# A change to a kernel

A Trainium2 kernel in raw Bass. Each change is traced through the code before it is run; then its result is given, and at the end why.

## The inputs

From the reference program:

~~~python
kernel_name = 'mk_vit_tower_d1_tok_img768_r4_1b4a77'
~~~

The reference program's inputs, by name, type and shape:

~~~text
x: float32 [32, 3, 96, 96]
L0_tok_W_repr: float32 [5, 3]
L0_tok_b_repr: float32 [5]
L0_tok_W_proj: float32 [5, 192, 256]
L0_tok_b_proj: float32 [5, 192]
L0_attn_W_qkv: float32 [2304, 192]
L0_attn_W_out: float32 [192, 768]
L0_ffn_gate_w: float32 [192, 8]
L0_ffn_gate_b: float32 [8]
L0_ffn_w1: float32 [8, 192, 768]
L0_ffn_b1: float32 [8, 768]
L0_ffn_w2: float32 [8, 768, 192]
L0_ffn_b2: float32 [8, 192]
~~~

## The kernel

This version passes the check below. Parts that the changes do not touch are left out, as marked.

~~~python
from contextlib import ExitStack
import numpy as np
import concourse.bass as bass
from concourse import mybir
ALU = mybir.AluOpType
ACT = mybir.ActivationFunctionType
AX = mybir.AxisListType
F32 = mybir.dt.float32
F32R = mybir.dt.float32r
BF16 = mybir.dt.bfloat16
FP16 = mybir.dt.float16
U32 = mybir.dt.uint32
I32 = mybir.dt.int32
IMAGES, CHANNELS, SIDE, PATCH = 32, 3, 96, 16
GRID = SIDE // PATCH
PER_IMAGE = GRID * GRID
TOKENS = IMAGES * PER_IMAGE
REPR, D = 5, 192
HEADS, DH = 12, 64
HD = HEADS * DH
EXPERTS, FF = 8, 768
P = 128
NB = 4
BT = TOKENS // NB
TT = 96
NT = BT // TT
KX = CHANNELS * PATCH * PATCH // P
DA, DB = 128, 64
PAIRS = HEADS // 2
GROUP = 2
GT = GROUP * PER_IMAGE
NU = BT // GT
HALF = 64
SPAN = HALF + PER_IMAGE
WIDTH = HEADS * PER_IMAGE
PADDED = GROUP * NU * HALF
EPS = 1e-5
LOGIT_SCALE = 8.0
MASKED = -1.0e30
SLOT = 128
FFT = (TOKENS + EXPERTS * (SLOT - 1)) // SLOT
FCH = FF // P
UP = FF + FF // 2 + FCH
SPARE_ROW = TOKENS
FULL = TOKENS // SLOT
WQ_PIECES = [slice(0, HD + 2 * P), slice(HD + 2 * P, 3 * HD)]
ACC = [0, 1, 2, 3]
SIDE_BANKS, TR_BANK, SMALL_BANK = (4, 5), 6, 7
IDS_BANK, FX_BANKS, Y_BANKS = 4, (7, 4), (5, 6)
QK = [("q", 0), ("k", 0), ("q", 1), ("k", 1)] + [("q", c) for c in range(2, PAIRS)] + [("k", c) for c in range(2, PAIRS)]
QK_FIRST = 8
VALUES = [("v", g, f) for g in range(NU) for f in range(2)]
OPENING = [("bias",)] + [("tok", t) for t in range(NT)] + [("xt", t) for t in range(NT)] + QK + VALUES
MIDDLE = ([("tok", t) for t in range(NT)] + [("xt", t) for t in range(NT)] + [("o", 0), ("o", 1)]
          + QK[0:2] + [("gt", 0)] + QK[2:3] + [("o", 2)] + QK[3:5] + [("gt", 1)] + QK[5:8] + [("gt", 2)] + QK[8:]
          + VALUES)
FINAL = [("o", 0), ("gt", 0), ("o", 1), ("o", 2), ("gt", 1), ("gt", 2)]
assert len(MIDDLE) % len(ACC) == 0
def product(key, b, opening=False):
    if opening:
        n, blocks = OPENING.index(key), 0
    elif isinstance(b, int) and b == NB - 1:
        n, blocks = len(OPENING) + FINAL.index(key), b
    else:
        n, blocks = len(OPENING) + MIDDLE.index(key), b
    return n % len(ACC), n // len(ACC) + blocks * (len(MIDDLE) // len(ACC))
def pieces(t):
    found, tok, end = [], t * TT, (t + 1) * TT
    while tok < end:
        image, at = divmod(tok, PER_IMAGE)
        whole = (end - tok) // PER_IMAGE if at == 0 else 0
        images, n = (whole, PER_IMAGE) if whole else (1, min(PER_IMAGE - at, end - tok))
        found.append((tok - t * TT, images, n, image * HALF + at))
        tok += images * n
    return found
PIECES = [pieces(t) for t in range(NT)]
def build(nc, xT, w_proj, reps, b_proj, w_qkv, w_out, gate_w, gate_b, w1_b1, w2, b2, out):
    table = nc.dram_tensor("token_table", [TOKENS + 1, 2 * D], F32, kind="Internal").ap()
    with ExitStack() as ctx:
        def sb(name, shape, dt=F32):
            return ctx.enter_context(nc.sbuf_tensor(name, shape, dt))
        def sb_shared(*tensors):
            handles = []
            for i, (name, shape, dt) in enumerate(tensors):
                if i < len(tensors) - 1:
                    with nc.sbuf_tensor(name, shape, dt) as t:
                        handles.append(t)
                else:
                    handles.append(sb(name, shape, dt))
            return handles
        def sem(name):
            return ctx.enter_context(nc.semaphore(name))
        psum = ctx.enter_context(nc.psum_tensor("psum", [P, 8, 512], F32))
# ... lines 94 to 118 left out
        before = sb("before", [TT, TT], BF16)
        all1 = sb("all1", [TT, TT], BF16)
        minus_half = sb("minus_half", [TT, 1])
        iota_i = sb("iota_i", [TT, SLOT], I32)
        iota = sb("iota", [TT, SLOT])
        left_i = sb("left_i", [TT, NT], I32)
        left = sb("left", [TT, NT])
        bounds = sb("bounds", [TT, FULL + 1])
        xb = sb("xb", [P, KX, BT])
# ... lines 128 to 134 left out
        kT = kT2[:, 0, :, :]
        probs = kT2[0:SPAN, 1, :, :].rearrange("p k n -> p (k n)").rearrange("p (s n) -> p s n", s=NU)
        wp = late[:, 0:2 * REPR * D].rearrange("p (h r e) -> p h r e", h=2, r=REPR)
        oT = sb("oT", [P, PAIRS, BT])
        top = sb("top", [SPAN, 2, HEADS])
        total = sb("total", [SPAN, 2, HEADS])
        share = sb("share", [SPAN, 2, HEADS])
        rows = sb("rows", [TT, NT, 2 * D])
        xn = rows[:, :, D:2 * D]
        xn2A = sb("xn2A", [DA, BT])
        xn2B = sb("xn2B", [DB + 1, BT])
        stats = sb("stats", [TT, 2, NT, 6])
        mv = sb("mv", [TT, 2, NT, 2])
        veps = sb("veps", [TT, 2, NT])
        rstd = sb("rstd", [TT, 2, NT])
        lg = sb("lg", [TT, NT, EXPERTS])
        lgmax = sb("lgmax", [TT, NT, 8])
        lgidx = sb("lgidx", [TT, NT, 8], U32)
        chosen = sb("chosen", [TT, NT])
        onehot = sb("onehot", [TT, NT, EXPERTS], BF16)
        onehots = sb("onehots", [TT, NB * NT, EXPERTS], BF16)
        place = sb("place", [TT, NT, EXPERTS])
        rank = sb("rank", [TT, NT])
        over = sb("over", [TT, NT, FULL])
        nth = sb("nth", [TT, NB * NT])
        slot_f = sb("slot_f", [TT, NT])
        at_slot = sb("at_slot", [TT, NB * NT, SLOT], FP16)
        filled = sb("filled", [TT, EXPERTS])
        steps9 = sb("steps9", [TT, EXPERTS, FULL])
        ntile = sb("ntile", [TT, EXPERTS])
        tend = sb("tend", [TT, EXPERTS])
        first = sb("first", [TT, EXPERTS])
        firsts = sb("firsts", [TT, NB * NT, EXPERTS])
        tile_f = sb("tile_f", [TT, NB * NT])
        in_tile = sb("in_tile", [TT, NB * NT, FFT], FP16)
        grid = sb("grid", [1, FFT, EXPERTS])
        te = sb("te", [1, FFT])
        tile_expert = sb("tile_expert", [1, FFT], I32)
        ids = sb("ids", [SLOT, FFT], U32)
        zeros = sb("zeros", [1, 2 * D])
        xbf = xb[:, :, :].rearrange("p k n -> p (k n)")
# ... lines 176 to 196 left out
        free = [sem(f"acc_free{i}") for i in ACC]
        sc_full, sc_free = sem("sc_full"), sem("sc_free")
        tr_full, tr_free = sem("tr_full"), sem("tr_free")
        av_full, av_free = sem("av_full"), sem("av_free")
        small_full, small_free = sem("small_full"), sem("small_free")
        exp_ready = sem("exp_ready")
        probs_ready = sem("probs_ready")
        ln_stats = sem("ln_stats")
        ln_rstd = sem("ln_rstd")
        xn_ready = sem("xn_ready")
        xn_hi_ready = sem("xn_hi_ready")
        rows_ready = sem("rows_ready")
        hres_ready = sem("hres_ready")
        onehot_ready = sem("onehot_ready")
        rows_sent = sem("rows_sent")
        in_tile_ready = sem("in_tile_ready")
        ids_full, ids_ready = sem("ids_full"), sem("ids_ready")
        dve_step = sem("dve_step")
        pool_step = sem("pool_step")
        waited = {"dve": sem("dve_waited"), "pool": sem("pool_waited")}
        ident_ready = sem("ident_ready")
        consts_ready = sem("consts_ready")
        weff_ready = [sem(f"weff_ready{c}") for c in range(CHANNELS)]
        scaled = sem("scaled")
        tiles_ready = sem("tiles_ready")
        xg_here = [sem(f"xg_here{i}") for i in range(4)]
        fxt_full, fx_ready = sem("fxt_full"), sem("fx_ready")
        w1_ready, up_full, hid_ready = sem("w1_ready"), sem("up_full"), sem("hid_ready")
        down_full, y_ready = sem("down_full"), sem("y_ready")
        res_ready = sem("res_ready")
        yo_free = sem("yo_free")
        out_sent = [sem(f"out_sent{i}") for i in range(4)]
        def acc(bank):
            return psum[:, ACC[bank], :]
        def taken(eng, slot):
            bank, before_it = slot
            eng.wait_ge(free[bank], before_it + 1)
        def all_taken(eng, keys, b, opening=False, following=None):
            last = {}
            for key in keys:
                last[product(key, b, opening)[0]] = product(key, b, opening)
            for bank, slot in last.items():
                if following is None or bank != following[0]:
                    taken(eng, slot)
        def complete(eng, slot):
            bank, before_it = slot
            eng.wait_ge(full[bank], before_it + 1)
        def in_images(w, at, images, n):
            if images == 1:
                return w[:, at:at + n]
            return w[:, at:at + images * HALF].rearrange("p (i n) -> p i n", i=images)[:, :, 0:n]
        def in_tile_of(src, col, images, n):
            a = src[:, col:col + images * n]
            return a if images == 1 else a.rearrange("p (i n) -> p i n", i=images)
        def tokens_of(w):
            return w.rearrange("p (i n) -> p i n", n=HALF)[:, :, 0:PER_IMAGE]
        def passed(name, eng):
            eng.sem_inc(waited[name], 1)
        block = ctx.enter_context(nc.Block())
# ... lines 256 to 271 left out
            def load_x(b):
                sp.wait_ge(xn_ready, NT * b)
                sp.dma_start(xb[:, :, :], xT[b]).then_inc(x_here, 16)
# ... lines 275 to 277 left out
            def send_rows(b):
                sp.wait_ge(rows_ready, NT * b + NT + 1)
                sp.dma_start(table[b * BT:(b + 1) * BT, :].rearrange("(t p) d -> p t d", p=TT),
                             rows[:, :, :]).then_inc(rows_sent, 16)
# ... lines 282 to 289 left out
        def _(pe):
            def into(slot):
                bank, before_it = slot
                pe.wait_ge(free[bank], before_it)
                return acc(bank)
            def tokens(t, slot):
                dst = into(slot)
                for k in range(KX):
                    mm = pe.matmul(dst[0:TT, 0:D], xb[:, k, t * TT:(t + 1) * TT], weff[:, k // 2, k % 2, :],
                                   start=(k == 0), stop=(k == KX - 1))
                mm.then_inc(full[slot[0]], 1)
            def turn_xn(t, slot, ready, src, col):
                dst = into(slot)
                pe.wait_ge(*ready)
                pe.transpose(dst[0:DA, 0:TT], src[:, t, col:col + DA], ident[0:TT, 0:TT])
                pe.transpose(dst[0:DB, TT:2 * TT], src[:, t, col + DA:col + D],
                             ident[0:TT, 0:TT]).then_inc(full[slot[0]], 1)
            def split_product(dst, parts):
                for i, (lhsT, rhs) in enumerate(parts):
                    mm = pe.matmul(dst, lhsT, rhs, start=(i == 0), stop=(i == len(parts) - 1))
                return mm
            def heads(which, c, slot):
                dst = into(slot)
                col = (0 if which == "q" else HD) + c * P
                cs = slice(col, col + P)
                split_product(dst[:, 0:BT], [
                    (wqA_hi[:, cs], tokens_of(xnA_hi)), (wqA_hi[:, cs], tokens_of(xnA_lo)), (wqA_lo[:, cs], tokens_of(xnA_hi)),
                    (wqB[:, cs], tokens_of(xnB)), (wqB[:, cs], tokens_of(xnB_lo2))]).then_inc(full[slot[0]], 1)
            def values(g, f, slot):
                dst = into(slot)
                col = 2 * HD + f * (HD // 2)
                cs = slice(col, col + HD // 2)
                images = slice(g * GROUP * HALF, g * GROUP * HALF + SPAN)
                split_product(dst[0:SPAN, 0:HD // 2], [
                    (xnA_hi[:, images], wqA_hi[:, cs]), (xnA_lo[:, images], wqA_hi[:, cs]),
                    (xnA_hi[:, images], wqA_lo[:, cs]), (xnB[:, images], wqB[:, cs]),
                    (xnB_lo2[:, images], wqB[:, cs])]).then_inc(full[slot[0]], 1)
            def scores(g, b):
                pe.wait_ge(sc_free, NU * b + g + 1)
                for c in range(PAIRS):
                    for i in range(GROUP):
                        t0 = g * GT + i * PER_IMAGE
                        for k in range(2):
                            heads_ = slice(DH * k, DH * (k + 1))
                            mm = pe.matmul(psum[HALF * i:HALF * i + PER_IMAGE, SIDE_BANKS[k],
                                                c * PER_IMAGE:(c + 1) * PER_IMAGE],
                                           qT[heads_, c, t0:t0 + PER_IMAGE], kT[heads_, c, t0:t0 + PER_IMAGE],
                                           start=True, stop=True)
                mm.then_inc(sc_full, 1)
            def turn_probs(g, b):
                pe.wait_ge(probs_ready, NU * b + g + 1)
                pe.wait_ge(tr_free, NU * b + g + 1)
                for j in range(HEADS):
                    for i in range(GROUP):
                        image = slice(HALF * i, HALF * i + PER_IMAGE)
                        cols = slice(j * PER_IMAGE, (j + 1) * PER_IMAGE)
                        mm = pe.matmul(psum[image, TR_BANK, cols], probs[image, g, cols], ident[image, image],
                                       start=True, stop=True)
                mm.then_inc(tr_full, 1)
            def attend(g, b):
                pe.wait_ge(tr_free, NU * b + g + 2)
                pe.wait_ge(av_free, NU * b + g + 1)
                for c in range(PAIRS):
                    for k in range(2):
                        col, j = (2 * c + k) * DH, k * PAIRS + c
                        for i in range(GROUP):
                            image = slice(HALF * i, HALF * i + PER_IMAGE)
                            at = (PAIRS + c) * PER_IMAGE
                            mm = pe.matmul(psum[DH * k:DH * (k + 1), SIDE_BANKS[i], at:at + PER_IMAGE],
                                           v[image, g, col:col + DH],
                                           probsT[image, g % 2, j * PER_IMAGE:(j + 1) * PER_IMAGE],
                                           start=True, stop=True)
                mm.then_inc(av_full, 1)
            def project(t, slot, b):
                dst = into(slot)
                pe.wait_ge(av_free, NU * b + (TT * (t + 1) - 1) // GT + 2)
                for c in range(PAIRS):
                    mm = pe.matmul(dst[0:TT, 0:D], oT[:, c, t * TT:(t + 1) * TT], wo[:, c, :],
                                   start=(c == 0), stop=(c == PAIRS - 1))
                mm.then_inc(full[slot[0]], 1)
            def gate(b, t0=0, t1=NT):
                dst = psum[:, SMALL_BANK, :]
                if t0 == 0:
                    pe.wait_ge(small_free, 2 * b + 1)
                for t in range(t0, t1):
                    taken(pe, product(("gt", t), b))
                    pe.matmul(dst[0:TT, t * EXPERTS:(t + 1) * EXPERTS], xn2A[:, t * TT:(t + 1) * TT], gwA[:, :],
                              start=True, stop=False)
                    mm = pe.matmul(dst[0:TT, t * EXPERTS:(t + 1) * EXPERTS], xn2B[:, t * TT:(t + 1) * TT], gwB[:, :],
                                   start=False, stop=True)
                if t1 == NT:
                    mm.then_inc(small_full, 1)
            def ranks(b):
                pe.wait_ge(small_free, 2 * b + 2)
                pe.wait_ge(onehot_ready, b + 1)
                dst = psum[:, SMALL_BANK, :]
                for t in range(NT):
                    col = t * EXPERTS
                    for e in range(t):
                        pe.matmul(dst[0:TT, col:col + EXPERTS], all1[:, :], onehot[:, e, :],
                                  start=(e == 0), stop=False)
                    pe.matmul(dst[0:TT, col:col + EXPERTS], before[:, :], onehot[:, t, :], start=(t == 0), stop=True)
                col = NT * EXPERTS
                for t in range(NT):
                    mm = pe.matmul(dst[0:TT, col:col + EXPERTS], all1[:, :], onehot[:, t, :],
                                   start=(t == 0), stop=(t == NT - 1))
                mm.then_inc(small_full, 1)
            def keep_clock(n, bank):
                for _ in range(n):
                    pe.transpose(psum[:, bank, 0:P], ident[:, :], ident[:, :])
            pe.wait_ge(ident_ready, 1)
            keep_clock(32, SMALL_BANK)
            pe.wait_ge(wp_here, 32)
            slot = product(("bias",), 0, opening=True)
            dst = into(slot)
            for r in range(REPR):
                for i in range(2):
                    pe.matmul(dst[0:TT, 0:D], br[:, r:r + 1].to_broadcast([P, TT]), wp[:, i, r, :],
                              start=(r == 0 and i == 0), stop=False)
            pe.wait_ge(br_here, 16)
            pe.matmul(dst[0:TT, 0:D], ones[0:REPR, :], bp[:, :], start=False, stop=True).then_inc(full[slot[0]], 1)
            pe.wait_ge(x_here, 16)
            order = [0, 2, 1]
            for c in order:
                pe.wait_ge(weff_ready[c], 1)
                for t in range(NT):
                    slot = product(("tok", t), 0, opening=True)
                    dst = into(slot) if c == order[0] else acc(slot[0])
                    for i in range(2):
                        mm = pe.matmul(dst[0:TT, 0:D], xb[:, 2 * c + i, t * TT:(t + 1) * TT], weff[:, c, i, :],
                                       start=(c == order[0] and i == 0), stop=(c == order[-1] and i == 1))
                    if c == order[-1]:
                        mm.then_inc(full[slot[0]], 1)
            for t in range(NT):
                turn_xn(t, product(("xt", t), 0, opening=True), (xn_ready, t + 1), xn, 0)
# ... lines 425 to 441 left out
                def project_to(t):
                    project(t, product(("o", t), b), b)
                def turn_rows(t):
                    turn_xn(t, product(("gt", t), b), (rows_ready, NT * b + t + 2), rows, D)
                def next_values(*which):
                    for g, f in which:
                        values(g, f, product(("v", g, f), b))
                def products(*keys):
                    for key in keys:
                        heads(*key, product(key, b))
                def attend_next(g):
                    turn_probs(g + 1, b)
                    attend(g, b)
# ... lines 455 to 472 left out
                def turn_tokens(t):
                    turn_xn(t, product(("xt", t), b), (xn_ready, NT * b + NT + t + 1), xn, 0)
# ... lines 475 to 517 left out
            def turn_x(r, i):
                j = r * 4 + i
                dst = psum[:, FX_BANKS[i % 2], :]
                pe.wait_ge(xg_here[i % 4], r * 16 + 16 * (i // 4 + 1))
                pe.wait_ge(fx_ready, j)
                pe.transpose(dst[0:DA, 0:SLOT], xg[i % 4][:, D:D + DA], ident[:, :])
                pe.transpose(dst[0:DB, SLOT:2 * SLOT], xg[i % 4][:, D + DA:2 * D], ident[:, :]).then_inc(fxt_full, 1)
            def up(r, i):
                j, p2 = r * 4 + i, i % 2
# ... lines 527 to 529 left out
                for c in range(0, FCH, 2):
                    at = c // 2 * P
                    for k in range(2):
                        pe.matmul(psum[:, 2 * p2 + k, at:at + SLOT], wA[:, (c + k) * P:(c + k + 1) * P], fxA[p2],
                                  start=True, stop=False)
                    for k in range(2):
                        rows_ = slice(DB * k, DB * (k + 1))
                        mm = pe.matmul(psum[:, 2 * p2 + k, at:at + SLOT], wB[rows_, at:at + P], fxB[p2][rows_, :],
                                       start=False, stop=True)
                mm.then_inc(up_full, 1)
            def down(r, i):
                j = r * 4 + i
                e = pe.value_load(tile_expert[0:1, bass.ds(j, 1)], min_val=0, max_val=EXPERTS - 1)
                pe.wait_ge(y_ready, j)
                for c in range(FCH):
                    if c % 2 == 0:
                        pe.wait_ge(hid_ready, FCH // 2 * j + c // 2 + 2)
                    mm = pe.matmul(psum[:, Y_BANKS[i % 2], 0:D], hidT[i % 2][:, c * P:(c + 1) * P],
                                   w2s[:, bass.ds(e, 1), c, :], start=(c == 0), stop=(c == FCH - 1))
                mm.then_inc(down_full, 1)
            keep_clock(24, TR_BANK)
            pe.wait_ge(in_tile_ready, 1)
            for i in range(NB * NT):
                mm = pe.matmul(psum[:, IDS_BANK, 0:FFT], at_slot[:, i, :], in_tile[:, i, :],
                               start=(i == 0), stop=(i == NB * NT - 1))
            mm.then_inc(ids_full, 1)
            pe.wait_ge(tiles_ready, 1)
            pe.wait_ge(w2_here, 16)
            keep_clock(16, TR_BANK)
            turn_x(0, 0)
            turn_x(0, 1)
            up(0, 0)
            def four_tiles(r, last):
                for i in range(4):
                    if not last or i < 3:
                        up(r, i + 1)
                    if not last or i < 2:
                        turn_x(r, i + 2)
                    down(r, i)
            with pe.Fori(0, FFT // 4 - 1) as r:
                four_tiles(r, False)
            four_tiles(FFT // 4 - 1, True)
        @block.scalar
        def _(act):
# ... lines 574 to 589 left out
            def take_xn_hi(t, slot):
                complete(act, slot)
                src = acc(slot[0])
                for col, images, n, at in PIECES[t]:
                    act.copy(in_images(xnA_hi, at, images, n), in_tile_of(src, col, images, n))
                    for i in range(2):
                        cp = act.copy(in_images(xnB[i * DB:(i + 1) * DB, :], at, images, n),
                                      in_tile_of(src[0:DB, :], TT + col, images, n))
                cp.then_inc(xn_hi_ready, 1)
            def take_q(c, slot):
                complete(act, slot)
                act.copy(qT[:, c, :], acc(slot[0])[:, 0:BT]).then_inc(free[slot[0]], 1)
            def take_k(c, slot):
                complete(act, slot)
                act.copy(kT[:, c, :], acc(slot[0])[:, 0:BT]).then_inc(free[slot[0]], 1)
            def exponentials(g, b):
                act.wait_ge(sc_free, NU * b + g + 2)
                act.activation(probs[:, g, :], probs[:, g, :], ACT.Exp, scale=LOGIT_SCALE).then_inc(exp_ready, 1)
            def take(w, c, slot):
                (take_q if w == "q" else take_k)(c, slot)
            def take_v(g, f, slot):
                complete(act, slot)
                act.copy(v[0:SPAN, g, f * (HD // 2):(f + 1) * (HD // 2)],
                         acc(slot[0])[0:SPAN, 0:HD // 2]).then_inc(free[slot[0]], 1)
            def take_probs(g, b):
                act.wait_ge(tr_full, NU * b + g + 1)
                act.copy(probsT[:, g % 2, :], psum[0:SPAN, TR_BANK, 0:WIDTH]).then_inc(tr_free, 1)
            def take_attended(g, b):
                act.wait_ge(av_full, NU * b + g + 1)
                src = psum[:, SIDE_BANKS[0]:SIDE_BANKS[1] + 1, WIDTH // 2:WIDTH]
                act.copy(oT[:, :, g * GT:(g + 1) * GT].rearrange("p c (i n) -> p i c n", i=GROUP),
                         src.rearrange("p i (c n) -> p i c n", c=PAIRS)).then_inc(av_free, 1)
# ... lines 622 to 631 left out
            def body(b, last):
                def next_values(*which):
                    for g, f in which:
                        take_v(g, f, product(("v", g, f), b))
                def take_rows(t):
                    slot = product(("gt", t), b)
                    complete(act, slot)
                    act.copy(xn2A[:, t * TT:(t + 1) * TT], acc(slot[0])[:, 0:TT])
                    act.copy(xn2B[0:DB, t * TT:(t + 1) * TT],
                             acc(slot[0])[0:DB, TT:2 * TT]).then_inc(free[slot[0]], 1)
                def heads(*keys):
                    for key in keys:
                        take(*key, product(key, b))
                if last:
                    for g in range(2):
                        take_probs(g + 1, b)
                        take_attended(g, b)
                    take_probs(3, b)
                    take_attended(2, b)
                    take_rows(0)
                    take_attended(3, b)
                    take_rows(1)
                    act.wait_ge(rows_ready, NT * b + NT + 1)
                    act.dma_start(table[b * BT:(b + 1) * BT, :].rearrange("(t p) d -> p t d", p=TT),
                                  rows[:, :, :]).then_inc(rows_sent, 16)
                    take_rows(2)
                    return
                for g in range(3):
                    take_probs(g + 1, b)
                    take_attended(g, b)
                    take_xn_hi(g, product(("xt", g), b))
                take_attended(3, b)
                heads(*QK[0:2])
                take_rows(0)
                heads(*QK[2:5])
                take_rows(1)
                heads(*QK[5:8])
                take_rows(2)
                heads(*QK[8:])
                next_values((0, 0), (0, 1))
                exponentials(0, b + 1)
                next_values((1, 0), (1, 1))
                exponentials(1, b + 1)
                next_values((2, 0), (2, 1))
                exponentials(2, b + 1)
                next_values((3, 0))
                take_probs(0, b + 1)
                next_values((3, 1))
                exponentials(3, b + 1)
# ... lines 681 to 686 left out
            def take_w1(r, i):
                e = act.value_load(tile_expert[0:1, bass.ds(r * 4 + i, 1)], min_val=0, max_val=EXPERTS - 1)
                act.copy(w1_tile[i % 4], w1s[:, bass.ds(e, 1), :].rearrange("p o f -> p (o f)")).then_inc(w1_ready, 1)
            def gelu(r, i):
                j, p2 = r * 4 + i, i % 2
                act.wait_ge(up_full, j + 1)
                for c in range(FCH):
                    ge = act.activation(hidT[p2][:, c * P:(c + 1) * P],
                                        psum[:, 2 * p2 + c % 2, c // 2 * P:(c // 2 + 1) * P], ACT.Gelu,
                                        bias=w1_tile[i][:, UP - FCH + c:UP - FCH + c + 1])
                    if c % 2:
                        ge.then_inc(hid_ready, 1)
            for i in range(3):
                take_w1(0, i)
            def four_tiles(r, last):
                for i in range(4):
                    gelu(r, i)
                    if not last or i < 1:
                        act.wait_ge(hid_ready, FCH // 2 * (r * 4 + i) + 1)
                        take_w1(r, i + 3)
# ... lines 707 to 710 left out
        def _(dve):
            steps = [0]
            def own(ins):
                ins.then_inc(dve_step, 1)
                steps[0] += 1
                dve.wait_ge(dve_step, steps[0])
            def layernorm_stats(src, kind, t):
                own(dve.bn_stats(stats[:, kind, t, :], src))
                passed("dve", dve)
                dve.bn_aggr(mv[:, kind, t, :], stats[:, kind, t, :]).then_inc(ln_stats, 1)
            def layernorm(dst, src, kind, t, n_before):
                dve.wait_ge(ln_rstd, n_before + 1)
                return dve.tensor_scalar(dst, src, mv[:, kind, t, 0:1], rstd[:, kind, t:t + 1],
                                         ALU.subtract, ALU.mult)
            def take_tokens(t, slot):
                complete(dve, slot)
                dve.tensor_tensor(h[:, t, :], acc(slot[0])[0:TT, 0:D], bias[:, :], ALU.add).then_inc(free[slot[0]], 1)
                taken(dve, slot)
                layernorm_stats(h[:, t, :], 0, t)
            def take_xn_lo(t, slot, n_before):
                dve.wait_ge(xn_hi_ready, n_before + 1)
                src = acc(slot[0])
                for col, images, n, at in PIECES[t]:
                    dve.tensor_tensor(in_images(xnA_lo, at, images, n), in_tile_of(src, col, images, n),
                                      in_images(xnA_hi, at, images, n), ALU.subtract)
                    ins = dve.tensor_tensor(in_images(xnB_lo, at, images, n),
                                            in_tile_of(src[0:DB, :], TT + col, images, n),
                                            in_images(xnB[0:DB, :], at, images, n), ALU.subtract)
                ins.then_inc(free[slot[0]], 1)
            def split_wqA(i):
                cols = WQ_PIECES[i]
                dve.wait_ge(wq_hi_ready, 2 * i + 1)
                dve.tensor_tensor(wqA_lo[:, cols], wqA_in[:, cols], wqA_hi[:, cols], ALU.subtract).then_inc(wq_split, 1)
            def split_wqB(i):
                cols = WQ_PIECES[i]
                dve.wait_ge(wq_hi_ready, 2 * i + 2)
                dve.tensor_tensor(wqB[DB:2 * DB, cols], wqB_in[0:DB, cols], wqB[0:DB, cols],
                                  ALU.subtract).then_inc(wq_split, 1)
            def over_sides(a):
                return a.rearrange("p (k c) -> p k c", k=2)
            def soften(g, b):
                dve.wait_ge(sc_full, NU * b + g + 1)
                sc = psum[0:SPAN, SIDE_BANKS[0]:SIDE_BANKS[1] + 1, 0:WIDTH // 2].rearrange("p k (c n) -> p k c n", c=PAIRS)
                most = over_sides(top[:, g % 2, :])
                own(dve.tensor_reduce(most, sc, AX.X, ALU.max))
                dve.tensor_tensor(probs[:, g, :].rearrange("p (k c n) -> p k c n", k=2, c=PAIRS), sc,
                                  most.unsqueeze(3).to_broadcast([SPAN, 2, PAIRS, PER_IMAGE]),
                                  ALU.subtract).then_inc(sc_free, 1)
            def normalise(g, b):
                dve.wait_ge(exp_ready, NU * b + g + 1)
                ex = probs[:, g, :].rearrange("p (h n) -> p h n", h=HEADS)
                own(dve.tensor_reduce(total[:, g % 2, :], ex, AX.X, ALU.add))
                own(dve.reciprocal(share[:, g % 2, :], total[:, g % 2, :]))
                dve.tensor_tensor(ex, ex, share[:, g % 2, :].unsqueeze(2).to_broadcast([SPAN, HEADS, PER_IMAGE]),
                                  ALU.mult).then_inc(probs_ready, 1)
            dve.sem_inc(small_free, 1)
            dve.sem_inc(rows_ready, 1)
# ... lines 768 to 773 left out
            dve.memset(xn_hi[:, :, :].bitcast(F32), 0.0)
            dve.memset(psum[:, SIDE_BANKS[0]:TR_BANK + 1, :], 0.0).then_inc(sc_free, 1)
            dve.wait_ge(wp_here, 32)
            for c in range(CHANNELS - 1):
                for r in range(REPR):
# ... lines 779 to 781 left out
                    else:
# ... lines 783 to 786 left out
                        else:
                            ins.then_inc(weff_ready[c], 1)
            split_wqA(0)
            taken(dve, product(("bias",), 0, opening=True))
# ... lines 791 to 802 left out
            dve.memset(filled[:, :], 0.0)
            own(dve.tensor_copy(left[:, :], left_i[:, :]))
            def soften_all(b):
                soften(0, b)
                normalise(0, b)
                soften(1, b)
                soften(2, b)
                normalise(1, b)
                normalise(2, b)
                soften(3, b)
            soften_all(0)
            def body(b, last):
                lns = NT + b * 2 * NT
                after = lns + (0 if last else NT)
                def take_o(t):
                    slot = product(("o", t), b)
                    complete(dve, slot)
                    dve.tensor_tensor(rows[:, t, 0:D], acc(slot[0])[0:TT, 0:D], hres[:, t, :],
                                      ALU.add).then_inc(free[slot[0]], 1)
                    taken(dve, slot)
                    layernorm_stats(rows[:, t, 0:D], 1, t)
                def finish_row(t):
                    layernorm(rows[:, t, D:2 * D], rows[:, t, 0:D], 1, t, after + t).then_inc(rows_ready, 1)
                def choose_experts():
                    dve.wait_ge(small_full, 2 * b + 1)
                    dve.tensor_copy(lg[:, :, :].rearrange("p t e -> p (t e)"),
                                    psum[0:TT, SMALL_BANK, 0:NT * EXPERTS]).then_inc(small_free, 1)
                    dve.wait_ge(small_free, 2 * b + 2)
                    passed("dve", dve)
                    for t in range(NT):
                        ins = dve.max(lgmax[:, t, :], lg[:, t, :])
                    own(ins)
                    passed("dve", dve)
                    for t in range(NT):
                        ins = dve.max_index(lgidx[:, t, :], lgmax[:, t, :], lg[:, t, :])
                    own(ins)
                    own(dve.tensor_copy(chosen[:, :], lgidx[:, :, 0]))
                    dve.tensor_tensor(onehot[:, :, :], iota[:, 0:EXPERTS].unsqueeze(1).to_broadcast([TT, NT, EXPERTS]),
                                      chosen[:, :].unsqueeze(2).to_broadcast([TT, NT, EXPERTS]),
                                      ALU.is_equal).then_inc(onehot_ready, 1)
                def rank_tokens(b):
                    dve.wait_ge(small_full, 2 * b + 2)
                    rk = psum[:, SMALL_BANK, :]
                    own(dve.tensor_tensor(place[:, :, :], rk[0:TT, 0:NT * EXPERTS].rearrange("p (t e) -> p t e", t=NT),
                                          filled[:, :].unsqueeze(1).to_broadcast([TT, NT, EXPERTS]), ALU.add))
                    dve.tensor_tensor(filled[:, :], rk[0:TT, NT * EXPERTS:(NT + 1) * EXPERTS], filled[:, :],
                                      ALU.add).then_inc(small_free, 1)
                    own(dve.tensor_tensor(place[:, :, :], place[:, :, :], onehot[:, :, :], ALU.mult))
                    own(dve.tensor_reduce(rank[:, :], place[:, :, :], AX.X, ALU.add))
                    own(dve.tensor_tensor(over[:, :, :], rank[:, :].unsqueeze(2).to_broadcast([TT, NT, FULL]),
                                          bounds[:, 1:FULL + 1].unsqueeze(1).to_broadcast([TT, NT, FULL]), ALU.is_ge))
                    tiles = slice(b * NT, (b + 1) * NT)
                    own(dve.tensor_reduce(nth[:, tiles], over[:, :, :], AX.X, ALU.add))
                    own(dve.scalar_tensor_tensor(slot_f[:, :], nth[:, tiles], -float(SLOT), rank[:, :], ALU.mult, ALU.add))
                    for t in range(NT):
                        ins = dve.tensor_scalar(at_slot[:, b * NT + t, :],
                                                iota[:, :], slot_f[:, t:t + 1], left[:, t:t + 1], ALU.is_equal, ALU.mult)
                    own(ins)
                    dve.tensor_copy(onehots[:, tiles, :], onehot[:, :, :])
                    own(dve.tensor_scalar(left[:, :], left[:, :], -float(BT), None, ALU.add))
                if last:
                    normalise(3, b)
                    rank_tokens(b - 1)
                    dve.wait_ge(hres_ready, NB)
                    dve.wait_ge(rows_sent, 16 * b + 16)
                    for t in range(NT):
                        take_o(t)
                        finish_row(t)
                    choose_experts()
                    rank_tokens(b)
                    return
                dve.wait_ge(hres_ready, b + 1)
                take_tokens(0, product(("tok", 0), b))
                normalise(3, b)
# ... lines 877 to 903 left out
            dve.tensor_tensor(in_tile[:, :, :], iota[:, 0:FFT].unsqueeze(1).to_broadcast([TT, NB * NT, FFT]),
                              tile_f[:, :].unsqueeze(2).to_broadcast([TT, NB * NT, FFT]),
                              ALU.is_equal).then_inc(in_tile_ready, 1)
            own(dve.tensor_tensor(grid[:, :, :], tend[0:1, :].unsqueeze(1).to_broadcast([1, FFT, EXPERTS]),
                                  iota[0:1, 0:FFT].unsqueeze(2).to_broadcast([1, FFT, EXPERTS]), ALU.is_le))
            own(dve.tensor_reduce(te[:, :], grid[:, :, :], AX.X, ALU.add))
            dve.wait_ge(ids_full, 1)
            dve.tensor_scalar(ids[:, :], psum[:, IDS_BANK, 0:FFT], -1.0, float(TOKENS), ALU.mult,
                              ALU.add).then_inc(ids_ready, 1)
            own(dve.tensor_scalar(te[:, :], te[:, :], float(EXPERTS - 1), None, ALU.min))
            dve.tensor_copy(tile_expert[:, :], te[:, :]).then_inc(tiles_ready, 1)
            dve.wait_ge(tiles_ready, 1)
            def take_x(r, i):
                j, src = r * 4 + i, psum[:, FX_BANKS[i % 2], :]
                e = dve.value_load(tile_expert[0:1, bass.ds(j, 1)], min_val=0, max_val=EXPERTS - 1)
                dve.wait_ge(fxt_full, j + 1)
                dve.tensor_copy(fxA[i % 2], src[0:DA, 0:SLOT])
                for k in range(2):
                    cp = dve.tensor_copy(fxB[i % 2][k * DB:(k + 1) * DB, :], src[0:DB, SLOT:2 * SLOT])
                cp.then_inc(fx_ready, 1)
                dve.tensor_tensor(res[i % 4], xg[i % 4][:, 0:D], b2s[:, bass.ds(e, 1), :].rearrange("p o d -> p (o d)"),
                                  ALU.add).then_inc(res_ready, 1)
            def finish(r, i):
                j = r * 4 + i
                dve.wait_ge(down_full, j + 1)
                dve.wait_ge(res_ready, j + 1)
                dve.wait_ge(yo_free, j + 1)
                dve.tensor_tensor(yo[i % 4], psum[:, Y_BANKS[i % 2], 0:D], res[i % 4], ALU.add).then_inc(y_ready, 1)
            dve.wait_ge(b2_here, 16)
            take_x(0, 0)
            take_x(0, 1)
            def four_tiles(r, last):
                for i in range(4):
                    if not last or i < 2:
                        take_x(r, i + 2)
                    finish(r, i)
# ... lines 940 to 943 left out
        def _(pool):
            pools = [0]
            def own(ins):
                ins.then_inc(pool_step, 1)
                pools[0] += 1
                pool.wait_ge(pool_step, pools[0])
# ... lines 950 to 960 left out
            for r in range(1, REPR):
# ... lines 962 to 966 left out
                else:
                    ins.then_inc(weff_ready[CHANNELS - 1], 1)
            pool.affine_select(out=before[:, :], in_=before[:, :], compare_op=ALU.is_gt, fill=0.0, base=0,
                               pattern=[[1, TT]], channel_multiplier=-1).then_inc(consts_ready, 1)
            def inverse_std(kind, t, n_before, n_own):
                pool.wait_ge(ln_stats, n_before + 1)
                passed("pool", pool)
                pool.tensor_scalar(veps[:, kind, t:t + 1], mv[:, kind, t, 1:2], EPS, None,
                                   ALU.add).then_inc(pool_step, 1)
                pool.wait_ge(pool_step, n_own)
                pool.tensor_tensor(rstd[:, kind, t:t + 1], veps[:, kind, t:t + 1], minus_half[:, :],
                                   ALU.pow).then_inc(ln_rstd, 1)
# ... lines 979 to 981 left out
            def body(b, last):
                lns = NT + b * 2 * NT
                if not last:
                    for t in range(NT):
                        inverse_std(0, t, lns + t, consts + lns + t + 1)
                after = lns + (0 if last else NT)
                for t in range(NT):
                    inverse_std(1, t, after + t, consts + after + t + 1)
                if not last:
                    keep_h(b + 1)
            def keep_h(b):
                pool.wait_ge(xn_ready, NT * b + NT)
                pool.wait_ge(rows_ready, NT * b + 1)
                passed("pool", pool)
                pool.tensor_copy(hres[:, :, :], h[:, :, :]).then_inc(hres_ready, 1)
            keep_h(0)
            with pool.Fori(0, NB - 1) as b:
                body(b, False)
            body(NB - 1, True)
            pool.wait_ge(inits_out, 16)
            pool.wait_ge(rows_sent, 16 * NB + 16)
            pool.wait_ge(ids_ready, 1)
            def gather(j):
                if j >= 4:
                    pool.wait_ge(res_ready, j - 3)
                pool.indirect_dma_start(out=xg[j % 4], out_offset=None, in_=table,
                                        in_offset=bass.IndirectOffsetOnAxis(ap=ids[:, j:j + 1], axis=0)
                                        ).then_inc(xg_here[j % 4], 16)
            for j in range(4):
                gather(j)
            for j in range(FFT):
                if j + 4 < FFT:
                    gather(j + 4)
                pool.wait_ge(y_ready, j + 2)
                pool.indirect_dma_start(out=out, out_offset=bass.IndirectOffsetOnAxis(ap=ids[:, j:j + 1], axis=0),
# ... lines 1017 to 1023 left out
def kernel(x, L0_tok_W_repr, L0_tok_b_repr, L0_tok_W_proj, L0_tok_b_proj, L0_attn_W_qkv, L0_attn_W_out,
# ... lines 1025 to 1029 left out
    arrays = {
# ... lines 1031 to 1033 left out
        "reps": np.tile(np.r_[np.asarray(L0_tok_W_repr).reshape(-1), np.asarray(L0_tok_b_repr)], (P, 1)),
# ... lines 1035 to 1049 left out
    for name in arrays:
        arrays[name] = np.ascontiguousarray(arrays[name])
        args.append(nc.dram_tensor(name, arrays[name].shape, F32, kind="ExternalInput").ap())
    args.append(nc.dram_tensor("out", [TOKENS, D], F32, kind="ExternalOutput").ap())
# ... lines 1054 to 1057 left out
~~~

## The check

Each version is built for the chip and then run in the instruction-level simulator with its race detector on. The run must end, and the outputs must be finite and agree with the reference within bounds. A version can fail by a data race, a semaphore race, a deadlock, NaN or inf, wrong values, a read of memory that it has not written, or a refusal by the build. The simulator fills memory that was never written with NaN and refuses most reads of bytes that still belong to an earlier tile.

## Change 1, to the kernel above

~~~diff
--- before.py
+++ after.py
@@ -147,7 +147,6 @@
         mv = sb("mv", [TT, 2, NT, 2])
         veps = sb("veps", [TT, 2, NT])
         rstd = sb("rstd", [TT, 2, NT])
-        lg = sb("lg", [TT, NT, EXPERTS])
         lgmax = sb("lgmax", [TT, NT, 8])
         lgidx = sb("lgidx", [TT, NT, 8], U32)
         chosen = sb("chosen", [TT, NT])
@@ -209,6 +208,7 @@
         hres_ready = sem("hres_ready")
         onehot_ready = sem("onehot_ready")
         rows_sent = sem("rows_sent")
+        slot_ready, at_slot_ready = sem("slot_ready"), sem("at_slot_ready")
         in_tile_ready = sem("in_tile_ready")
         ids_full, ids_ready = sem("ids_full"), sem("ids_ready")
         dve_step = sem("dve_step")
@@ -550,6 +550,8 @@
             keep_clock(24, TR_BANK)
             pe.wait_ge(in_tile_ready, 1)
             for i in range(NB * NT):
+                if i == (NB - 1) * NT:
+                    pe.wait_ge(at_slot_ready, 1)
                 mm = pe.matmul(psum[:, IDS_BANK, 0:FFT], at_slot[:, i, :], in_tile[:, i, :],
                                start=(i == 0), stop=(i == NB * NT - 1))
             mm.then_inc(ids_full, 1)
@@ -825,22 +827,21 @@
                     layernorm(rows[:, t, D:2 * D], rows[:, t, 0:D], 1, t, after + t).then_inc(rows_ready, 1)
                 def choose_experts():
                     dve.wait_ge(small_full, 2 * b + 1)
-                    dve.tensor_copy(lg[:, :, :].rearrange("p t e -> p (t e)"),
-                                    psum[0:TT, SMALL_BANK, 0:NT * EXPERTS]).then_inc(small_free, 1)
-                    dve.wait_ge(small_free, 2 * b + 2)
-                    passed("dve", dve)
+                    lg = psum[0:TT, SMALL_BANK, 0:NT * EXPERTS].rearrange("p (t e) -> p t e", t=NT)
                     for t in range(NT):
                         ins = dve.max(lgmax[:, t, :], lg[:, t, :])
                     own(ins)
                     passed("dve", dve)
                     for t in range(NT):
                         ins = dve.max_index(lgidx[:, t, :], lgmax[:, t, :], lg[:, t, :])
-                    own(ins)
+                    ins.then_inc(small_free, 1)
+                    dve.wait_ge(small_free, 2 * b + 2)
                     own(dve.tensor_copy(chosen[:, :], lgidx[:, :, 0]))
                     dve.tensor_tensor(onehot[:, :, :], iota[:, 0:EXPERTS].unsqueeze(1).to_broadcast([TT, NT, EXPERTS]),
                                       chosen[:, :].unsqueeze(2).to_broadcast([TT, NT, EXPERTS]),
                                       ALU.is_equal).then_inc(onehot_ready, 1)
                 def rank_tokens(b):
+                    dve.tensor_copy(onehots[:, b * NT:(b + 1) * NT, :], onehot[:, :, :])
                     dve.wait_ge(small_full, 2 * b + 2)
                     rk = psum[:, SMALL_BANK, :]
                     own(dve.tensor_tensor(place[:, :, :], rk[0:TT, 0:NT * EXPERTS].rearrange("p (t e) -> p t e", t=NT),
@@ -853,12 +854,15 @@
                                           bounds[:, 1:FULL + 1].unsqueeze(1).to_broadcast([TT, NT, FULL]), ALU.is_ge))
                     tiles = slice(b * NT, (b + 1) * NT)
                     own(dve.tensor_reduce(nth[:, tiles], over[:, :, :], AX.X, ALU.add))
-                    own(dve.scalar_tensor_tensor(slot_f[:, :], nth[:, tiles], -float(SLOT), rank[:, :], ALU.mult, ALU.add))
+                    ins = dve.scalar_tensor_tensor(slot_f[:, :], nth[:, tiles], -float(SLOT), rank[:, :], ALU.mult, ALU.add)
+                    if b == NB - 1:
+                        ins.then_inc(slot_ready, 1)
+                        return
+                    own(ins)
                     for t in range(NT):
-                        ins = dve.tensor_scalar(at_slot[:, b * NT + t, :],
-                                                iota[:, :], slot_f[:, t:t + 1], left[:, t:t + 1], ALU.is_equal, ALU.mult)
+                        ins = dve.tensor_scalar(at_slot[:, b * NT + t, :], iota[:, :], slot_f[:, t:t + 1],
+                                                left[:, t:t + 1], ALU.is_equal, ALU.mult)
                     own(ins)
-                    dve.tensor_copy(onehots[:, tiles, :], onehot[:, :, :])
                     own(dve.tensor_scalar(left[:, :], left[:, :], -float(BT), None, ALU.add))
                 if last:
                     normalise(3, b)
@@ -998,6 +1002,11 @@
             with pool.Fori(0, NB - 1) as b:
                 body(b, False)
             body(NB - 1, True)
+            pool.wait_ge(slot_ready, 1)
+            for t in range(NT):
+                ins = pool.tensor_scalar(at_slot[:, (NB - 1) * NT + t, :], iota[:, :], slot_f[:, t:t + 1],
+                                         left[:, t:t + 1], ALU.is_equal, ALU.mult)
+            ins.then_inc(at_slot_ready, 1)
             pool.wait_ge(inits_out, 16)
             pool.wait_ge(rows_sent, 16 * NB + 16)
             pool.wait_ge(ids_ready, 1)
~~~

### Trace

1. The diff, hunk by hunk.
- SBUF: `lg` ([TT, NT, EXPERTS] F32) goes.
- Semaphores: `slot_ready` and `at_slot_ready` are added.
- PE: `pe.wait_ge(at_slot_ready, 1)` at `i == (NB - 1) * NT` of the ids matmuls.
- DVE `choose_experts`: `lg` becomes a view of PSUM bank 7. The copy goes, along with one `passed`. The `small_free` increment and its wait move to `max_index`, replacing an `own`.
- DVE `rank_tokens`: the copy `onehot` → `onehots` moves from the end to the first line. For `b == NB - 1` the function increments `slot_ready` and returns, skipping the `at_slot` writes and the `left` update.
- Pool: after `body(NB - 1, True)` it waits for `slot_ready`, writes the last NT tiles of `at_slot`, and increments `at_slot_ready`.

2. Constants: TOKENS = 32·36 = 1152, BT = 288, NT = 288/96 = 3, NB = 4, so NB·NT = 12. The view is `psum[0:96, 7, 0:24]` reshaped to [96, 3, 8], so `lg[:, t, :]` has 8 elements, as before. SBUF only shrinks.

3. Are the new operands of `max` and `max_index` legal? VectorE reads PSUM. `max` has one PSUM input, while `max_index` reads `lgmax` from SBUF and `lg` from PSUM, so each has at most one PSUM tensor. The output `lgidx` stays in SBUF. Nothing objectionable shows here.

4. Can PE overwrite bank 7 while the two searches read it? `gate` finishes with `small_full` = 2b+1, which DVE awaits. `ranks` begins with `pe.wait_ge(small_free, 2 * b + 2)`. `small_free` starts at 1 by `sem_inc`. For b = 0, `gate` needs 1, the last `max_index` makes it 2, and `rank_tokens(0)` makes it 3, which `gate` of b = 1 needs (2·1+1). For b = 1 it goes 3, 4, 5. For b = 3 it goes 7, 8, 9. The increment sits on the last of three `max_index` on an in-order queue, so the reads precede the release. The bank is held for longer, but it is ordered.

5. Does losing `own` after `max_index` expose `lgidx`? `dve.wait_ge(small_free, 2 * b + 2)` follows directly, and the sum reaches 2b+2 only by that increment, because the earlier ones give 2b+1. The `chosen` copy therefore reads landed data. The lost `passed` only bumps `dve_waited`, which no printed line waits on. The wait on `small_full` still stands ahead of `max`.

6. Pool tiles. The wait on `slot_ready` = 1 follows the completion of the last `scalar_tensor_tensor`, which writes `slot_f`. `left` was last written in `rank_tokens(2)` under `own`, so DVE had already waited for it. Its value is then reduced by 3·288, which matches what the former DVE writes would have read. `iota` was read by DVE long before; its writer lies in lines left out. All operands are SBUF, which GpSimd can reach. The indices are 9, 10 and 11.

7. Is any reader of tiles 9..11 unguarded? PE reaches i = 9 and waits on `at_slot_ready`, incremented on the third Pool write. Must the first two Pool writes also have landed? Each Q7 core does its own share of each instruction in turn, and the same core owns the same partitions, so the third's completion over all cores follows the other two. PE's wait is sufficient.

8. Is there a cycle? Pool's wait for `slot_ready` needs DVE's `rank_tokens(3)`, which needs PE's `ranks(3)`, which needs `onehot_ready` = 4 and `small_free` = 8. None of those needs Pool beyond `body(3)`, which precedes the wait in Pool's program. Pool's later `ids_ready` wait needs `ids_full`, hence `at_slot_ready`, which Pool has already given. No cycle.

9. The early return skips `left` and an `own` for `slot_f`. In the printed lines nothing on DVE reads `left` or `slot_f` afterwards; lines 877 to 903 are left out. `nth` is written under `own` before the return.

10. The moved copy. `rank_tokens` now starts with `dve.tensor_copy(onehots[:, b * NT:(b + 1) * NT, :], onehot[:, :, :])`. Who writes `onehot`, and what has DVE waited on since? The writer is the last line of `choose_experts`: `dve.tensor_tensor(onehot[:, :, :], ...).then_inc(onehot_ready, 1)`. It is not wrapped in `own`, and DVE has no wait on `onehot_ready` in the printed lines.

11. The former place of the copy came after `dve.wait_ge(small_full, 2 * b + 2)`. PE increments that only after `pe.wait_ge(onehot_ready, b + 1)`, so that wait carried the writer's completion back to DVE. The same wait still protects `place * onehot`. The copy now stands one line ahead of it.

12. Does the caller put a wait between? Take the last block, b = 3, which is fully printed: `choose_experts()` then `rank_tokens(b)`. The DVE stream is `tensor_tensor` writing `onehot` (96×3×8 BF16), then at once `tensor_copy` reading all of it, then `wait_ge(small_full, 8)`. There is no semaphore wait and no other instruction between them.

13. Does DVE's queue order close it? Queue order is not completion here. The Trainium skill's VectorE page states that the drain between two Vector operations does not make a same-engine read-after-write safe, and that a reader with no semaphore was measured seeing the tail of the previous write stale. The kernel itself pays for such orders elsewhere: `own`, and `taken(dve, slot)` before `layernorm_stats` reads what DVE has just written. The suspicion holds: the read of `onehot` is unordered with its write.

14. For blocks 0..2, the order of `choose_experts` and `rank_tokens` lies partly in left-out lines. `rank_tokens(b - 1)` at the start of the last body suggests that ranking is delayed a block, with intervening `own` waits in `take_o`. In that case those copies are ordered, and block 3 is the exposed one.

15. On the write side, `onehots` for block 3 is followed by the `own` on `place`, so its readers after `rank_tokens` find it landed. The fault is only on the read of `onehot`.

16. Weighing. Bank 7 ordering, the Pool hand-off and the semaphore counts close. What remains is the adjacent pair in block 3, present on every schedule because the program order is fixed. The detector should report it whether or not the values come out stale; a stale value would in turn disturb `firsts` and the routing. The forecast is a data race on `onehot`, between DVE's `is_equal` write and the moved copy.

Verdict before the run: it fails with a data race (chance of passing: 6 in 100).

### Result

The version failed with a data race.

~~~text
RaceCondition: Single-core race (core 0)
READ(onehot) without proper synchronization with prior op WRITE(onehot) which is DVE instruction #324, but this READ is only synchronized with DVE instructions through #323.
Prior Instruction I-4091 : DVE TensorTensor wait:S[dve_step]>=114 out=[dt.bfloat16@onehot_set:[[24, 96], [1, 24]]] in=[dt.float32@iota_set:[[128, 96], [0, 3], [1, 8]], dt.float32@chosen_set:[[3, 96], [1, 3], [0, 8]]] op=AluOpType.is_equal  update:S[onehot_ready]++1
Current Instruction I-4092 : DVE TensorCopy out=[dt.bfloat16@onehots_set+72:[[96, 96], [1, 24]]] in=[dt.bfloat16@onehot_set:[[24, 96], [1, 24]]] 
~~~

## Trying a fix

Step 10 found this fault: DVE #324, I-4091, is the `is_equal` write of `onehot`, and I-4092 the moved copy; its offset 72 is 9·8, block 3. The copy must stand behind `small_full`, a wait the function already makes.

~~~diff
--- before.py
+++ after.py
@@ -842,6 +842,6 @@
                                       ALU.is_equal).then_inc(onehot_ready, 1)
                 def rank_tokens(b):
+                    dve.wait_ge(small_full, 2 * b + 2)
                     dve.tensor_copy(onehots[:, b * NT:(b + 1) * NT, :], onehot[:, :, :])
-                    dve.wait_ge(small_full, 2 * b + 2)
                     rk = psum[:, SMALL_BANK, :]
                     own(dve.tensor_tensor(place[:, :, :], rk[0:TT, 0:NT * EXPERTS].rearrange("p (t e) -> p t e", t=NT),
~~~

PE gives `small_full` its count 2b+2 only after waiting for `onehot_ready` b+1, so the copy now reads a completed `onehot`. It still precedes the early return, and the `own` on `place` behind it covers its write. No semaphore count or space changes. What could still show is a fault hidden so far in the searches from PSUM, in the Pool tiles of `at_slot`, or in the left-out lines; the trace closes the printed ones. Chance of passing: 88 in 100.

The patched version passed the check.

The run confirms the order that the forecast names and bears out the rest of change 1 in the same run; the patched version was not run on a chip. The patch cures the fault and adds no wait. It gives up the copy's early place: the copy can no longer run while PE computes `ranks`. The printed lines show no other place to mend.

## Why change 1 failed

The deciding rule comes from the message and from the Trainium skill's VectorE page: queue order does not make a same-engine read after write safe, and stale tails were measured on trn2. Before the change, the `small_full` wait carried the completion of the `onehot` write back to the Vector engine through PE. A chip is therefore exposed too.

The trace in hindsight. The forecast was right, by the true cause. Steps 10 to 13 decided it, and step 12 placed it in block 3.

Step 14 is false in "with intervening `own` waits in `take_o`". In the printed last body `take_o` runs after `rank_tokens(b - 1)`; the waits ahead of that call are those of `normalise(3, b)`. The rest of step 14, on blocks 0 to 2, rests on left-out lines. Steps 6 and 9 also name left-out lines.

The patched version keeps the bank 7 searches and the Pool hand-off and passed, which settles for the checker the doubts closed in steps 3 to 8.

To carry over. When a read is moved ahead of a semaphore wait on its engine's queue, find which earlier writes that wait was covering, even if it counts another engine's work, and check that a wait which implies their completion still stands before the read.
